# A change to a kernel

A Trainium2 kernel in raw Bass. Each change is traced through the code before it is run; then its result is given, and at the end why.

## The inputs

The reference program's inputs, by name, type and shape:

~~~text
L0_attn_x: float32 [8, 512, 128]
L0_attn_wq: float32 [1024, 128]
L0_attn_wk: float32 [256, 128]
L0_attn_wv: float32 [256, 128]
L0_attn_wo: float32 [128, 1024]
L0_attn_q_norm_w: float32 [64]
L0_attn_k_norm_w: float32 [64]
L0_ffn_router_w: float32 [8, 128]
L0_ffn_w1: float32 [8, 128, 256]
L0_ffn_w2: float32 [8, 256, 128]
L0_c: float32 [8, 128]
L0_wmod: float32 [128, 768]
L1_attn_Wq: float32 [128, 128]
L1_attn_bq: float32 [128]
L1_attn_Wk: float32 [128, 128]
L1_attn_bk: float32 [128]
L1_attn_Wv: float32 [128, 128]
L1_attn_bv: float32 [128]
L1_attn_Wo: float32 [128, 128]
L1_attn_bo: float32 [128]
L1_ffn_W_qkv: float32 [128, 384]
L1_ffn_b_qkv: float32 [384]
L1_ffn_W_gate: float32 [128, 8]
L1_ffn_b_gate: float32 [8]
L1_ffn_W_experts: float32 [8, 128, 128]
L1_ffn_b_experts: float32 [8, 128]
L1_c: float32 [8, 128]
L1_wmod: float32 [128, 768]
~~~

## The kernel

This version passes the check below. Parts that the changes do not touch are left out, as marked.

~~~python
from contextlib import ExitStack
import concourse.bass as bass
from concourse import mybir
F32 = mybir.dt.float32
BF16 = mybir.dt.bfloat16
ALU = mybir.AluOpType
ACT = mybir.ActivationFunctionType
AX = mybir.AxisListType
P = 128
B = 8
S = 512
TB = S // P
# ... lines 13 to 155 left out
def layer_norm(nc, m, layer, part, name):
    BUFS = 4
    with ExitStack() as c:
        sb = lambda n, s, d=F32: c.enter_context(nc.sbuf_tensor(name + n, s, d))
        pb = lambda n, s: c.enter_context(nc.psum_tensor(name + n, s, F32))
# ... lines 161 to 240 left out
def wait(eng, sem, value):
    if not (isinstance(value, int) and value <= 0):
        eng.wait_ge(sem, value)
def window_attention(nc, m, a):
    with ExitStack() as c:
        sb = lambda n, s, d=F32: c.enter_context(nc.sbuf_tensor("wa_" + n, s, d))
        pb = lambda n, s: c.enter_context(nc.psum_tensor("wa_" + n, s, F32))
# ... lines 248 to 259 left out
        half = sb("half", [P, P + 2])
# ... lines 261 to 295 left out
        with nc.Block() as block:
            @block.sync
            def _(sp_):
                sp_.dma_start(half[:, :], a["c_half"]).then_inc(s_const, 16)
# ... lines 300 to 312 left out
            def _(pe):
                pe.wait_ge(s_const, 32)
                pe.wait_ge(s_zero, 3)
                def project(b, j, n):
# ... lines 317 to 323 left out
                    elif n < RQ:
                        mm = pe.matmul(o, half[:, 0:P], ksq[:, n - M0, :], start=True, stop=True)
                    elif n == RQ:
                        o = o[:, 0:TB * HEADS].rearrange("p (t par g) -> p t par g", t=TB, par=2)
                        for t in range(TB):
                            for g in range(PAIRS):
                                mm = pe.matmul(o[:, t, :, g], qsq[:, g, t * P:(t + 1) * P], half[:, P:P + 2], start=True, stop=True)
# ... lines 331 to 337 left out
                def scores(b, t, j):
                    n = TB * b + t
                    if t == 0:
                        wait(pe, s_k, b + 1)
                    wait(pe, s_mult, n)
                    pe.sem_inc(s_pass, 1)
                    for par in range(2):
                        for g in range(PAIRS):
                            for sub in range(P // SUB):
                                at = t * P + SUB * sub
                                mm = pe.matmul(sp[SUB * sub:SUB * sub + SUB, par, g * WIN:(g + 1) * WIN],
                                               q[SLOT * par:SLOT * par + SLOT, j, g, at:at + SUB],
                                               kT[SLOT * par:SLOT * par + SLOT, j, g % 2, at:at + WIN],
                                               start=True, stop=True)
                    mm.then_inc(s_S, 1)
# ... lines 353 to 372 left out
                def slot(b, t, j):
                    if attends(b):
                        scores(b, t, j)
# ... lines 376 to 502 left out
QUADS = HEADS // QUAD
# ... lines 504 to 506 left out
def project(nc, m, a, sparse):
    tag = "ps_" if sparse else "pd_"
    KINDS = 3 if sparse else 2
    with ExitStack() as c:
        sb = lambda n, s, d=F32: c.enter_context(nc.sbuf_tensor(tag + n, s, d))
        pb = lambda n: c.enter_context(nc.psum_tensor(tag + n, [P, S], F32))
# ... lines 513 to 558 left out
        with nc.Block() as blk:
            @blk.sync
            def _(sp):
                for dst, src in loads:
                    sp.dma_start(dst, src).then_inc(s_load, 16)
                def emit(b, j, pair):
# ... lines 565 to 582 left out
            def _(pool):
# ... lines 584 to 589 left out
                def emit(b, j, pair):
# ... lines 591 to 595 left out
            def _(pe):
                pe.wait_ge(s_load, 16 * len(loads))
                pe.wait_ge(s_ones, 3)
                def emit(b, j, pair):
# ... lines 600 to 635 left out
            def _(act):
# ... lines 637 to 639 left out
                def emit(b, j, pair):
# ... lines 641 to 653 left out
                    wait(act, s_wr[j], WR * pair)
# ... lines 655 to 673 left out
            def _(dve):
                dve.wait_ge(s_load, 16 * len(loads))
                dve.wait_ge(s_ones, 3)
                def emit(b, j, pair):
# ... lines 678 to 687 left out
                    wait(dve, s_vw[j], VWR * pair)
# ... lines 689 to 707 left out
                    flat = lambda x: x.rearrange("p q t i d -> p (q t i) d")
                    vh = flat(v[:, j, :, :, :, :])[:, :, 0:HD1]
                    vp = [flat(vpart[:, j, :, :, :, :])[:, :, VW * k:VW * k + HD1] for k in range(3)]
                    vr = [flat(vrest[:, j, k, :, :, :, :]) for k in range(1)]
                    dve.tensor_copy(vp[0], vh).then_inc(s_split, 1)
                    wait(dve, s_split, 3 * b + 1)
                    dve.tensor_tensor(vr[0], vh, vp[0], ALU.subtract).then_inc(s_split, 1)
                    wait(dve, s_split, 3 * b + 2)
                    dve.tensor_copy(vp[1], vr[0]).then_inc(s_split, 1)
                    wait(dve, s_split, 3 * b + 3)
                    dve.tensor_tensor(vp[2], vr[0], vp[1], ALU.subtract).then_inc(s_vp, 1)
                    wait(dve, s_y, b + 1)
                    wait(dve, s_st, b - 1)
                    dve.tensor_tensor(z[:, j, :], y_p[:, :], qkc[:, j, 0, :], ALU.mult).then_inc(s_z, 1)
                    last_part()
                    wait(dve, s_st, b + 1)
                    dve.tensor_scalar(m.sd[:, b, :].rearrange("p (h t) -> p t h", t=TB),
                                      st_p[:, 0:TB * HEADS].rearrange("p (t h) -> p t h", t=TB), 0.0, None,
                                      ALU.max).then_inc(s_var, 1)
                batches(dve, emit)
SLOTS = 16
# ... lines 729 to 735 stand in the diff
GAINS = (0.85, 0.5, 0.3)
SLOPE = 1.0 / (S * 0.3989423 * 2.718281828 ** (-Z0 * Z0 / 2))
ROUNDER = 12582912.0
FINALS = (0, 1, 1, 2, 1, 1, 2, 1, 1, 2, 1, 1, 2, 0, 0, 0)
def search_attention(nc, m, a):
    with ExitStack() as c:
        sb = lambda n, s, d=F32: c.enter_context(nc.sbuf_tensor("se_" + n, s, d))
        pb = lambda n, s: c.enter_context(nc.psum_tensor("se_" + n, s, F32))
        sem = lambda n: nc.alloc_semaphore("se_" + n)
        STAT = 6
        VALUES, SIDE_EXP, SIDE_MASK = TB * QUAD * COL, 0, 1
        score_q = sb("score_q", [P, 2, 2, S], BF16)
        score_k = sb("score_k", [P, 2, 2, S], BF16)
        stack_q = sb("stack_q", [P, 2, 2, S], BF16)
        stack_k = sb("stack_k", [P, 2, 2, 2, S], BF16)
        vq = sb("vq", [P, 2, TB, QUAD, COL])
        vpq = sb("vpq", [P, 2, TB, QUAD, COL], BF16)
        nt = sb("nt", [P, 2, TILES])
        sd = sb("sd", [P, 2, TILES])
        cs = sb("cs", [P, 2, ROUNDS, TILES])
        err = sb("err", [P, TILES])
# ... lines 757 to 774 left out
        q_sel = sb("q_sel", [P, 2, TB, P], BF16)
        score_v = sb("score_v", [P, S])
# ... lines 777 to 788 left out
        ext = sb("ext", [P, 2, TILES + 1, 1 + 8])
# ... lines 790 to 800 left out
        floor = sb("floor", [P, 2, TB, QUAD])
        neg_i = sb("neg_i", [P, P], BF16)
        drop = sb("drop", [P, 2, QUAD, S], BF16)
        w = sb("w", [P, 2, QUAD, S])
        u_sb = sb("u_sb", [P, 2, S])
        tot = sb("tot", [P, TB, QUAD, VW])
        tot2 = sb("tot2", [P, TB, QUAD, VW])
        zr = sb("zr", [P, TB, QUAD, 1])
        cb = pb("cb", [P, 2, S])
        db = pb("db", [P, 2, S])
        h_p = pb("h_p", [P, S])
        g_p = pb("g_p", [P, S])
        u_p = [pb(f"u_p{i}", [P, S]) for i in range(2)]
        (s_load, s_init, s_ld0, s_ld1, s_vld0, s_vld1, s_kl0, s_kl1, s_st0, s_st1, s_cu, s_cf0, s_cf1, s_cnt, s_big, s_nt, s_po, s_cfin, s_du, s_df0, s_df1, s_flag, s_fin, s_top,
         s_sel, s_sp, s_fl, s_hp, s_gp, s_exp, s_mk, s_pv, s_u, s_f, s_tok, s_pass, s_pass2, s_pass3, s_split2, s_wk, s_zero, s_sb, s_mu, s_qm, s_qf, s_vu, s_vcp, s_nv, s_vc, s_vk) = map(sem, (
             "load", "init", "ld0", "ld1", "vld0", "vld1", "kl0", "kl1", "st0", "st1", "cu", "cf0", "cf1", "cnt", "big", "nt", "po", "cfin", "du", "df0", "df1", "flag", "fin", "top",
             "sel", "sp", "fl", "hp", "gp", "exp", "mk", "pv", "u", "f", "tok", "pass", "pass2", "pass3", "split", "wk", "zero", "sb", "mu", "qm", "qf", "vu", "vcp", "nv", "vc", "vk"))
        s_ld, s_kl, s_vld, s_st = (s_ld0, s_ld1), (s_kl0, s_kl1), (s_vld0, s_vld1), (s_st0, s_st1)
        s_cf, s_df = (s_cf0, s_cf1), (s_df0, s_df1)
        LD, KL = 4 * 16, 6 * 16
        TOPS = 7 + 6 + 4
# ... lines 822 to 828 stand in the diff
            if isinstance(g, int) and g < 4:
                return 2 * (g - 2) + (n > 0)
            if isinstance(g, int) and g > N + 1:
                return 4 + 4 * (N - 2) + 2 * (g - N - 2) + n - 1
            return 4 + 4 * (g - 4) + n
        def half(g, u):
            n = order.index(u)
            if isinstance(g, int):
                return use(g, u) // 2, use(g, u) % 2
            return 2 + 2 * (g - 4) + n // 2, n % 2
        def to(pe, g, u):
            before, k = half(g, u)
            wait(pe, s_df[k], before)
            return db[:, k, :]
        def used(eng, g, u):
            wait(eng, s_du, use(g, u) + 1)
            return db[:, half(g, u)[1], :]
        def freed(g, u):
            return s_df[half(g, u)[1]]
        def released(eng, g, u):
            before, k = half(g, u)
            wait(eng, s_df[k], before + 1)
        scores = lambda g: not isinstance(g, int) or g < N
        counts = lambda g: not isinstance(g, int) or 1 <= g <= N
        finals = lambda g: not isinstance(g, int) or 2 <= g <= N + 1
        keys = lambda g, back: not isinstance(g, int) or 0 <= g - back < N
# ... lines 855 to 857 left out
        def steps(eng, emit, looped=B):
            for g in range(QUADS):
                emit(g, g, lambda back, g=g: (g - back) // QUADS)
            with eng.Fori(1, looped) as b:
                for r in range(QUADS):
                    emit(QUADS * b + r, r, lambda back, r=r: b + (r - back) // QUADS)
            for g in range(QUADS * looped, N + 4):
                emit(g, g % QUADS, lambda back, g=g: (g - back) // QUADS)
        def alike(r, batch, back):
            return QUADS // 2 * batch(0) + (r - back) // 2
        def rows_of(i, more=0):
            return slice(64 * (i % 2), 64 * (i % 2) + ROWS + more)
        with nc.Block() as blk:
            @blk.sync
            def _(sp):
# ... lines 873 to 885 left out
                def for_scores(b, r):
                    stacks(b, r, [(score_q[:, r % 2, :, :], 0), (score_k[:, r % 2, :, :], 2)], s_ld[r % 2])
                sp.wait_ge(s_zero, 2)
                for_scores(0, 0)
                def emit(g, r, batch):
                    p = r % 2
                    if finals(g):
# ... lines 893 to 902 left out
                    if not isinstance(g, int) or g + 1 < N:
                        wait(sp, s_cu, TILES * g)
                        wait(sp, s_vu, g)
                        sp.sem_inc(s_pass3, 1)
                        for_scores(batch(-1), (r + 1) % QUADS)
                    if finals(g):
                        released(sp, g, "T")
                        for i in range(QUAD):
                            sp.dma_start(stack_q[64 * (i % 2) + ROWS:64 * (i % 2) + ROWS + STAT, p, i // 2, :],
                                         statT[STAT * i:STAT * i + STAT, p, :]).then_inc(s_st[p], 16)
                steps(sp, emit, B - 1)
            @blk.gpsimd
            def _(pool):
                pool.memset(score_k[:, :, :, :], 0.0).then_inc(s_zero, 1)
                pool.memset(one[:, :], 1.0).then_inc(s_init, 1)
                pool.memset(sel_b[:, :, :, :, :], 0.0).then_inc(s_po, 1)
                def emit(g, r, batch):
                    n = [0]
                    base = 2 if isinstance(g, int) and g == 0 else OLD * (g - 1) + NEW * g + 1
                    par, new = (r - 1) % 2, r % 2
                    def did(ins, s_=None):
                        if s_ is None:
                            n[0] += 1
                            ins.then_inc(s_po, 1)
                        else:
                            ins.then_inc(s_, 1)
                    def wait_own():
                        wait(pool, s_po, base + n[0])
                        pool.sem_inc(s_pass, 1)
# ... lines 932 to 938 stand in the diff
                        at = slice(8 * half, 8 * half + 8)
                        wait(pool, s_cnt, COUNTS * group + TILES * rnd + 8 * half + 8)
                        wait_own()
                        did(pool.tensor_scalar(err[:, at], cs[:, k, rnd, at], 0.5, S / 2 - AIM, ALU.mult, ALU.add))
                        wait_own()
                        did(pool.tensor_tensor(sq[:, at], err[:, at], err[:, at], ALU.mult))
                        did(pool.tensor_tensor(move[:, at], err[:, at], sd[:, k, at], ALU.mult))
                        wait_own()
                        did(pool.tensor_scalar(far[:, at], sq[:, at], 12.96, -SLOPE * GAINS[rnd], ALU.is_gt, ALU.mult))
                        wait_own()
                        did(pool.tensor_tensor(err[:, at], move[:, at], far[:, at], ALU.mult))
                        wait_own()
                        step = pool.tensor_tensor(nt[:, k, at], nt[:, k, at], err[:, at], ALU.add)
                        if rnd < ROUNDS - 2:
                            did(step, s_nt)
                        else:
                            did(step)
                            wait_own()
                            did(pool.tensor_scalar(level[:, k, at], nt[:, k, at], -1.0, None, ALU.mult), s_nt)
                    def fold(x, last):
                        for w_ in (8, 4, 2):
# ... lines 960 to 964 left out
                    def choose():
# ... lines 966 to 995 left out
                        did(pool.tensor_scalar(ext[:, par, TILES, 0:1], nt_v[:, :], -1.0, None, ALU.mult))
                        did(pool.tensor_scalar(low[:, par, :], nt[:, par, :], 0.0, None, ALU.is_ge))
                        did(pool.tensor_scalar(ext[:, par, 0:TILES, 0], nt[:, par, :], -1.0, None, ALU.mult))
                    def join():
                        wait(pool, s_qm, g)
                        wait_own()
                        did(pool.tensor_tensor(q_sel[0:HALF, :, 0:2, :], q_sel[0:HALF, :, 0:2, :], q_sel[0:HALF, :, 2:4, :], ALU.add))
                        wait_own()
                        did(pool.tensor_tensor(q_sel[0:HALF, :, 0, :], q_sel[0:HALF, :, 0, :], q_sel[0:HALF, :, 1, :], ALU.add), s_qf)
                    def close():
                        wait(pool, s_vc, g)
                        wait_own()
                        did(pool.tensor_scalar(err_v[:, :], cs_v[:, :], -0.5, S / 2 - AIM, ALU.mult, ALU.add))
                        did(pool.tensor_scalar(count[:, par, TILES:], cs_v[:, :], -0.5, S / 2 + 0.25, ALU.mult, ALU.add))
                        wait_own()
                        did(pool.tensor_tensor(sq_v[:, :], err_v[:, :], err_v[:, :], ALU.mult))
                        did(pool.tensor_scalar(count[:, par, :], count[:, par, :], ROUNDER, -ROUNDER, ALU.add, ALU.add))
                        wait_own()
                        did(pool.tensor_scalar(ok_v[:, :], sq_v[:, :], 12.96, None, ALU.is_le))
                        wait_own()
                        did(pool.tensor_tensor(solved[:, par, :], sel[:, :], ok_v[:, 0:1].to_broadcast([P, TILES]), ALU.mult))
                        wait_own()
# ... lines 1018 to 1043 stand in the diff
                        wait_own()
# ... lines 1045 to 1053 stand in the diff
                    assert n[0] == have, (n[0], have)
                pool.tensor_copy(sd[:, 0, :], m.sd[:, 0, 0:TILES]).then_inc(s_po, 1)
                pool.wait_ge(s_po, 2)
                pool.tensor_scalar(nt[:, 0, :], sd[:, 0, :], -Z0, None, ALU.mult).then_inc(s_nt, 1)
                steps(pool, emit)
            @blk.tensor
            def _(pe):
                pe.wait_ge(s_load, 16 * 10)
                pe.wait_ge(s_init, 1)
                def emit(g, r, batch):
                    def values(ch, back):
                        q, qr = g - back, (r - back) % 2
                        if ch == 0:
                            wait(pe, s_u, 2 * q)
                            wait(pe, s_vld[qr], 32 * (alike(r, batch, back) + 1))
                        wait(pe, s_exp, TILES * q + 4 * ch + 4)
                        for i in range(QUAD):
                            pe.matmul(u_p[0][COL * i:COL * i + COL, :], vq[:, qr, ch, i, :], w[:, ch % 2, i, :],
                                      start=(ch == 0), stop=(ch == TB - 1))
                        for i in range(QUAD):
                            mm = pe.matmul(u_p[1][COL * i:COL * i + COL, :], vpq[:, qr, ch, i, :], drop[:, ch % 2, i, :],
                                           start=(ch == 0), stop=(ch == TB - 1))
                        mm.then_inc(s_pv, 1)
                    tile = 0
                    for s in range(SLOTS):
                        if scores(g):
                            if s == 0:
                                wait(pe, s_ld[r % 2], LD * (alike(r, batch, 0) + 1))
# ... lines 1082 to 1089 stand in the diff
                        if finals(g) and s == 0:
                            o = to(pe, g, "flag")
                            wait(pe, s_cfin, g - 1)
                            pe.matmul(o[0:1, 0:TILES], one[:, :], fail[:, r % 2, :], start=True, stop=False)
                            pe.matmul(o[0:1, 0:TILES], one[:, :], low[:, r % 2, :], start=False, stop=True).then_inc(s_du, 1)
                        if s == LAG + 2 and ends(g):
                            values(TB - 1, 4)
                        back, k = unit(s)
                        if keys(g, back):
                            q = (r - back) % 2
                            ch, i = k // QUAD, k % QUAD
                            at = slice(ch * P, (ch + 1) * P)
                            if k == 0:
                                wait(pe, s_kl[q], KL * (alike(r, batch, 3) + 1))
                                wait(pe, s_st[q], 64 * (alike(r, batch, 3) + 1))
                            wait(pe, s_mk, TILES * (g - back) + k)
                            pe.matmul(g_p[:, :], stack_k[rows_of(i, STAT), q, SIDE_MASK, i // 2, at],
                                      stack_q[rows_of(i, STAT), q, i // 2, :], start=True, stop=True).then_inc(s_gp, 1)
                        back, k = late(s)
                        if keys(g, back):
                            q = (r - back) % 2
                            ch, i = k // QUAD, k % QUAD
                            at = slice(ch * P, (ch + 1) * P)
                            wait(pe, s_exp, TILES * (g - back) + k)
                            wait(pe, s_mk, TILES * (g - back) + k + 1)
                            pe.matmul(h_p[:, :], neg_i[:, :], drop[:, ch % 2, i, :], start=True, stop=False)
                            pe.matmul(h_p[:, :], stack_k[rows_of(i, STAT), q, SIDE_EXP, i // 2, at],
# ... lines 1117 to 1139 stand in the diff
                                wait(pe, s_u, 2 * (g - 3))
                                for t in range(TB):
                                    mm = pe.transpose(o[:, t * P:(t + 1) * P], u_sb[:, k, t * P:(t + 1) * P], m.ident[:, :])
                                mm.then_inc(s_du, 1)
                        if s == 14 and finals(g):
                            o = to(pe, g, "T").bitcast(BF16)
                            wait(pe, s_sp, g - 1)
                            for t in range(TB):
                                mm = pe.transpose(o[0:QUAD * STAT, t * P:(t + 1) * P],
                                                  stat_part[:, t, :, :, :].rearrange("p i k j -> p (i k j)"), m.ident_b[:, :])
                            mm.then_inc(s_du, 1)
                steps(pe, emit)
            @blk.scalar
            def _(act):
                def emit(g, r, batch):
                    def tally(group, p, n):
# ... lines 1156 to 1171 stand in the diff
                        if s < EARLY:
                            if counts(g):
                                for k in range(PACE):
                                    tally(g - 1, (r - 1) % 2, PACE * (SLOTS - EARLY + s) + k)
                        elif scores(g):
                            for k in range(PACE):
                                tally(g, r % 2, PACE * (s - EARLY) + k)
                        back, k = late(s)
                        if keys(g, back):
                            ch, i = k // QUAD, k % QUAD
# ... lines 1182 to 1188 stand in the diff
                            act.activation(side_v[:, :], score_v[:, :], ACT.Sign, bias=level_v[:, 0:1], scale=-1.0,
                                           accum_out=cs_v[:, 0:1]).then_inc(s_vc, 1)
                        if s == 15 and finals(g):
                            q = r % 2
                            wait(act, s_sp, g - 1)
                            wait(act, s_tok, g - 3)
                            act.activation(floor[:, q, :, :], stat[:, q, :, :, 1], ACT.Exp).then_inc(s_fl, 1)
                steps(act, emit)
            @blk.vector
            def _(dve):
                dve.memset(score_q[:, :, :, :], 0.0).then_inc(s_zero, 1)
                dve.wait_ge(s_load, 16 * 10)
                SUMS_AT = LAG + 4
                def carry():
                    dve.sem_inc(s_pass2, 1)
                def copy(g, p, j):
                    wait(dve, s_cu, TILES * g + j + 1)
                    carry()
                    dve.tensor_scalar(score[:, p, j, :], cb[:, j % 2, :], 1.0, LOW, ALU.mult, ALU.max,
                                      accum_out=rmax[:, p, j:j + 1]).then_inc(s_cf[j % 2], 1)
                def middle(g, r, batch, general):
                    q = r % 2
                    base = (TILES + 1) * (g - 2)
                    def eight(j):
                        wait(dve, s_wk, TILES * (g - 2) + j + 1)
                        carry()
                        dve.max(ext[:, q, j, 1:9], work[:, j % 8, :]).then_inc(s_fin, 1)
                    def take_out(j):
                        n = [0]
                        def did(ins):
                            n[0] += 1
                            ins.then_inc(s_top, 1)
# ... lines 1221 to 1227 stand in the diff
                            if k < 6:
                                wait_own()
                                did(dve.match_replace(score[:, q, j, :], top[:, k, :], score[:, q, j, :], LOW))
                        wait_own()
                        last = KEEP - 1 - 48
                        did(dve.tensor_copy(ext[:, q, j, 0:2], top[:, 6, last:last + 2]))
                        did(dve.memset(count[:, q, j:j + 1], float(KEEP)))
                        n[0] += 2
                        dve.sem_inc(s_top, 2)
                    tile = 0
                    for s in range(1, 13):
                        for _ in range(FINALS[s]):
                            eight(tile)
                            if general:
                                flag = dve.value_load(flags[0:1, 1 + tile:2 + tile], min_val=0, max_val=2 * P)
                                with dve.If(flag > 0):
                                    take_out(tile)
                                with dve.Else():
                                    dve.sem_inc(s_top, TOPS)
                                wait(dve, s_top, TOPS * (TILES * (g - 2) + tile + 1))
                            if scores(g):
                                copy(g, q, tile)
                            tile += 1
# ... lines 1251 to 1258 stand in the diff
                        return
                    ch, i = k // QUAD, k % QUAD
                    wait(dve, s_gp, TILES * (g - back) + k + 1)
                    wait(dve, s_pv, TB * (g - back) + ch - 1)
                    dve.tensor_scalar(drop[:, ch % 2, i, :], g_p[:, :], 0.0, None, ALU.is_lt).then_inc(s_mk, 1)
                def emit(g, r, batch):
                    q = r % 2
                    masks(g, 0)
                    if not finals(g):
                        tile = 0
                        for s in range(1, 13):
                            for _ in range(FINALS[s] if scores(g) else 0):
                                copy(g, q, tile)
                                tile += 1
# ... lines 1273 to 1278 stand in the diff
                            n[0] += 1
                            ins.then_inc(s_sel, 1)
                        def wait_own():
                            wait(dve, s_sel, 11 * (g - 2) + n[0])
                        o = used(dve, g, "flag")
                        dve.tensor_copy(flags[:, 1:], o[0:1, 0:TILES]).then_inc(s_flag, 1)
                        dve.tensor_reduce(flags[:, 0:1], o[0:1, 0:TILES], AX.X, ALU.max).then_inc(freed(g, "flag"), 1)
                        released(dve, g, "flag")
                        wait_own()
                        for k in range(2):
                            wait(dve, s_cf[k], TILES // 2 * (g - 1))
                        at = (r - 2) % QUADS * TILES
                        did(dve.tensor_tensor(largest[:, :], rmax[:, q, :], m.mean[:, batch(2), at:at + TILES], ALU.add))
                        wait_own()
# ... lines 1293 to 1306 stand in the diff
                                              count[:, q, :].unsqueeze(2).to_broadcast([P, TILES + 1, 9]), ALU.add))
                        wait_own()
                        did(dve.scalar_tensor_tensor(pick[:, 1, :, :], pick[:, 0, :, :], KEEP - 0.25, ext[:, q, :, :], ALU.is_gt, ALU.mult))
                        wait_own()
                        did(dve.scalar_tensor_tensor(pick[:, 2, :, :], pick[:, 0, :, :], KEEP + 1.25, pick[:, 1, :, :], ALU.is_lt, ALU.mult))
                        wait_own()
                        did(dve.tensor_reduce(thr[:, :], pick[:, 2, :, :], AX.X, ALU.add))
                        wait_own()
                        did(dve.tensor_tensor(thr_plain[:, :], thr[:, 0:TILES], plain[:, q, :], ALU.mult))
                        wait_own()
                        did(dve.scalar_tensor_tensor(thr_all[:, :], solved[:, q, :], thr[:, TILES:], thr_plain[:, :], ALU.mult, ALU.add))
                        wait_own()
                        st, sr = stat[:, q, :, :, :], stat_rest[:, :, :, :]
                        wait(dve, s_fl, g - 3)
                        dve.tensor_scalar(stat[:, q, :, :, 0].rearrange("p t i -> p i t"), thr_all[:, :].rearrange("p (i t) -> p i t", t=TB),
                                          -0.5, None, ALU.mult).then_inc(s_sel, 1)
                        dve.tensor_scalar(stat[:, q, :, :, 1].rearrange("p t i -> p i t"), largest[:, :].rearrange("p (i t) -> p i t", t=TB),
                                          0.0, -1.0, ALU.max, ALU.mult).then_inc(s_sel, 1)
                        n[0] += 2
                        wait_own()
                        if not isinstance(g, int) or g >= 3:
                            wait(dve, s_du, use(g - 1, "T") + 1)
                        pt = [stat_part[:, :, :, :, k] for k in range(3)]
                        did(dve.tensor_copy(pt[0], st))
                        wait_own()
                        did(dve.tensor_tensor(sr, st, pt[0], ALU.subtract))
                        wait_own()
                        dve.tensor_copy(pt[1], sr).then_inc(s_split2, 1)
# ... lines 1335 to 1351 stand in the diff
                        wait(dve, s_st[q], 64 * alike(r, batch, 2))
                        dve.tensor_copy(statT[:, q, :], o[0:QUAD * STAT, 0:S]).then_inc(freed(g, "T"), 1)
                def sums(g):
                    wait(dve, s_pv, TB * (g - 3))
                    if not isinstance(g, int) or g >= 5:
                        wait(dve, s_du, use(g - 1, "F1") + 1)
                    dve.tensor_copy(u_sb[:, 0, :], u_p[0][:, :]).then_inc(s_u, 1)
                    dve.tensor_copy(u_sb[:, 1, :], u_p[1][:, :]).then_inc(s_u, 1)
                def finish(g, r, batch):
                    n = [0]
                    q = (r - 4) % QUADS
                    def did(ins):
                        n[0] += 1
                        ins.then_inc(s_f, 1)
                    def wait_own():
                        wait(dve, s_f, 4 * (g - 4) + n[0])
                    parts = lambda x: x.rearrange("p (t i c) -> p t i c", t=TB, i=QUAD)
                    uT = parts(used(dve, g, "F0"))
                    mT = parts(used(dve, g, "F1"))
                    did(dve.tensor_copy(tot[:, :, :, :], mT[:, :, :, 0:VW]))
                    wait_own()
# ... lines 1373 to 1375 left out
                    released(dve, g, "F1")
# ... lines 1377 to 1381 left out
                    released(dve, g, "F0")
# ... lines 1383 to 1389 left out
def dense_attention(nc, m, a):
    with ExitStack() as c:
        sb = lambda n, s, d=F32: c.enter_context(nc.sbuf_tensor("dn_" + n, s, d))
        pb = lambda n, s: c.enter_context(nc.psum_tensor("dn_" + n, s, F32))
# ... lines 1394 to 1415 left out
        N = B * QUADS
        maxima = lambda g: not isinstance(g, int) or g < N
        turns = lambda g: not isinstance(g, int) or 1 <= g <= N
        keys = lambda g: not isinstance(g, int) or 2 <= g <= N + 1
        ends = lambda g: not isinstance(g, int) or g >= 3
        def steps(eng, emit, looped=B):
            for g in range(QUADS):
                emit(g, g, lambda back, g=g: (g - back) // QUADS)
            with eng.Fori(1, looped) as b:
                for r in range(QUADS):
                    emit(QUADS * b + r, r, lambda back, r=r: b + (r - back) // QUADS)
            for g in range(QUADS * looped, N + 3):
                emit(g, g % QUADS, lambda back, g=g: (g - back) // QUADS)
        def alike(r, batch, back):
            return QUADS // 2 * batch(0) + (r - back) // 2
        def rows_of(i, more=0):
            return slice(64 * (i % 2), 64 * (i % 2) + ROWS + more)
        with nc.Block() as blk:
            @blk.sync
            def _(sp):
# ... lines 1436 to 1447 left out
                def emit(g, r, batch):
                    odd = (r - 1) % 2
                    if not isinstance(g, int) or g + 1 < N:
# ... lines 1451 to 1465 left out
            def _(pe):
                pe.wait_ge(s_load, 16 * 8)
                def emit(g, r, batch):
                    def values(ch, back):
                        q, qr = g - back, (r - back) % 2
                        if ch == 0:
                            wait(pe, s_u, q)
                            wait(pe, s_vld[qr], 16 * (alike(r, batch, back) + 1))
# ... lines 1474 to 1478 left out
                    for s in range(SLOTS8):
# ... lines 1480 to 1509 left out
                        if s == 6 and ends(g):
                            wait(pe, s_u, g - 2)
                            if not isinstance(g, int) or g <= N:
# ... lines 1513 to 1624 left out
def experts(nc, m, a, gelu):
    tag = "ge_" if gelu else "li_"
    layer = 0 if gelu else 1
    with ExitStack() as c:
        sb = lambda n, s, d=F32: c.enter_context(nc.sbuf_tensor(tag + n, s, d))
        pb = lambda n, s: c.enter_context(nc.psum_tensor(tag + n, s, F32))
# ... lines 1631 to 1948 left out
def constants():
# ... lines 1950 to 1962 left out
    half = np.zeros((P, P + 2), np.float32)
    for i in range(2):
        half[HD0 * i:HD0 * (i + 1), HD0 * i:HD0 * (i + 1)] = 1.0 / HD0
        half[HD0 * i:HD0 * (i + 1), P + i] = 1.0 / HD0
    out["c_half"] = half
# ... lines 1968 to 1993 left out
~~~

## The check

Each version is built for the chip and then run in the instruction-level simulator with its race detector on. The run must end, and the outputs must be finite and agree with the reference within bounds. A version can fail by a data race, a semaphore race, a deadlock, NaN or inf, wrong values, a read of memory that it has not written, or a refusal by the build. The simulator fills memory that was never written with NaN and refuses most reads of bytes that still belong to an earlier tile.

## Change 1, to the kernel above

~~~diff
--- before.py
+++ after.py
@@ -729,7 +729,8 @@
 TILES = QUAD * TB
 ROUNDS = 3
 COUNTS = ROUNDS * TILES
-EARLY = 12
+EARLY = 8
+MASK_AT, SCORE_AT, TALLY_AT = 10, 12, 14
 PACE = COUNTS // SLOTS
 Z0 = 1.33
 AIM = KEEP - 3.5
@@ -822,7 +823,7 @@
         N = B * QUADS
         LAG = 1
         HALF = 64 + ROWS
-        OLD, NEW = 47, 6
+        OLD, NEW = 42, 11
         order = ["flag", "F0", "F1", "T"]
         def use(g, u):
             n = order.index(u)
@@ -932,7 +933,7 @@
                     def under(j, back):
                         group = g - back
                         wait(pool, s_cnt, COUNTS * group + COUNTS - TILES + j + 1)
-                        wait(pool, s_fin, (TILES + 1) * group + j - 7 if j >= 8 else (TILES + 1) * (group - 1) + 8 + j + 1)
+                        wait(pool, s_fin, (TILES + 1) * group + j - 6 if j >= 8 else (TILES + 1) * (group - 1) + 8 + j + 2)
                         pool.sem_inc(s_pass, 1)
                         pool.tensor_tensor(work[:, j % 8, :], side[:, j, :], score[:, (r - back) % 2, j, :], ALU.mult).then_inc(s_wk, 1)
                     def update(group, k, rnd, half):
@@ -1018,26 +1019,19 @@
                         did(pool.tensor_scalar(plain[:, par, :], solved[:, par, :], -1.0, 1.0, ALU.mult, ALU.add))
                         wait_own()
                         did(pool.tensor_tensor(fail[:, par, :], wide[:, :], plain[:, par, :], ALU.mult), s_cfin)
-                        wait(pool, s_fin, (TILES + 1) * (g - 1))
                         pool.sem_inc(s_pass, 1)
                         pool.tensor_tensor(score_v[:, :], side_v[:, :], score_v[:, :], ALU.mult).then_inc(s_vk, 1)
-                    if finals(g):
-                        for j in range(8, 12):
-                            under(j, 2)
-                    if counts(g):
-                        update(g - 1, par, 0, 1)
-                    if finals(g):
-                        for j in range(12, 14):
-                            under(j, 2)
+                    def unders(js, back):
+                        if finals(g) if back == 2 else counts(g):
+                            for j in js:
+                                under(j, back)
                     if counts(g):
                         update(g - 1, par, 1, 0)
-                    if finals(g):
-                        for j in range(14, 16):
-                            under(j, 2)
+                    unders((8, 9), 2)
                     if counts(g):
                         update(g - 1, par, 1, 1)
-                        for j in range(8):
-                            under(j, 1)
+                    unders(range(10, 16), 2)
+                    unders((0,), 1)
                     if scores(g) and not (isinstance(g, int) and g == 0):
                         wait_own()
                         did(pool.tensor_copy(sd[:, new, :], m.sd[:, batch(0), r * TILES:(r + 1) * TILES]))
@@ -1045,9 +1039,15 @@
                         did(pool.tensor_scalar(nt[:, new, :], sd[:, new, :], -Z0, None, ALU.mult), s_nt)
                     if counts(g):
                         choose()
+                    unders((1, 2), 1)
+                    if counts(g):
                         join()
                     if scores(g):
                         update(g, new, 0, 0)
+                    unders((3, 4, 5), 1)
+                    if scores(g):
+                        update(g, new, 0, 1)
+                    unders((6, 7), 1)
                     if counts(g):
                         close()
                     have = (OLD if counts(g) else 0) + (NEW if scores(g) else 0) - (isinstance(g, int) and g == 0)
@@ -1082,8 +1082,6 @@
                             for _ in range(FINALS[s]):
                                 i, t = tile // TB, tile % TB
                                 wait(pe, s_cf[tile % 2], TILES // 2 * g + tile // 2)
-                                if tile == 0:
-                                    wait(pe, s_vcp, g - 1)
                                 pe.matmul(cb[:, tile % 2, :], score_q[rows_of(i), r % 2, i // 2, t * P:(t + 1) * P],
                                           score_k[rows_of(i), r % 2, i // 2, :], start=True, stop=True).then_inc(s_cu, 1)
                                 tile += 1
@@ -1117,23 +1115,24 @@
                                       stack_q[rows_of(i, STAT), q, i // 2, :], start=False, stop=True).then_inc(s_hp, 1)
                             if i == 2 and ch >= 1:
                                 values(ch - 1, back)
-                        if s == 13 and counts(g):
-                            for k in range(2):
-                                wait(pe, s_cf[k], TILES // 2 * (g + 1 if scores(g) else N))
-                            wait(pe, s_vcp, g - 1)
+                        if s == MASK_AT and counts(g):
+                            if finals(g):
+                                released(pe, g, "flag")
                             wait(pe, s_sb, 2 * g)
                             for pair in range(2):
                                 for t in range(TB):
-                                    mm = pe.matmul(cb[0:HALF, pair, t * P:(t + 1) * P],
+                                    mm = pe.matmul(db[0:HALF, pair, t * P:(t + 1) * P],
                                                    sel_b[:, pair, t, :, :].rearrange("p h c -> p (h c)")[:, 0:HALF], m.ident_b[:, :],
                                                    start=True, stop=True)
                             mm.then_inc(s_mu, 1)
-                        if s == 14 and counts(g):
+                        if s == SCORE_AT and counts(g):
                             wait(pe, s_qf, g)
                             for pair in range(2):
-                                mm = pe.matmul(cb[:, 0, :], q_sel[0:HALF, pair, 0, :], score_k[0:HALF, (r - 1) % 2, pair, :],
+                                mm = pe.matmul(db[:, 0, :], q_sel[0:HALF, pair, 0, :], score_k[0:HALF, (r - 1) % 2, pair, :],
                                                start=(pair == 0), stop=(pair == 1))
                             mm.then_inc(s_vu, 1)
+                        if s == 13 and counts(g):
+                            wait(pe, s_vcp, g)
                         if s == 13 and ends(g):
                             for k in range(2):
                                 o = to(pe, g, f"F{k}")
@@ -1156,16 +1155,14 @@
                         rnd, half, col = n // TILES, n // 8 % 2, n % TILES
                         if n % 8 == 0:
                             wait(act, s_nt, 5 * group + 1 + (2 * (rnd - 1) + half + 1 if rnd else 0))
-                        if n in (0, 8):
-                            for k in range(2):
-                                wait(act, s_cf[k], TILES // 2 * group + 4 * (half + 1))
+                        if rnd == 0:
+                            wait(act, s_cf[col % 2], TILES // 2 * group + col // 2 + 1)
                         wait(act, s_cnt, COUNTS * group + n - 1)
                         if rnd < ROUNDS - 1:
                             act.activation(junk[:, n % 2, :], score[:, p, col, :], ACT.Sign, bias=nt[:, p, col:col + 1],
                                            accum_out=cs[:, p, rnd, col:col + 1]).then_inc(s_cnt, 1)
                         else:
-                            if col % 8 == 0:
-                                wait(act, s_wk, TILES * (group - 1) + col + 8)
+                            wait(act, s_wk, TILES * (group - 1) + col + 1)
                             act.activation(side[:, col, :], score[:, p, col, :], ACT.Sign, bias=level[:, p, col:col + 1],
                                            scale=-1.0, accum_out=cs[:, p, rnd, col:col + 1]).then_inc(s_cnt, 1)
                     for s in range(SLOTS):
@@ -1182,7 +1179,7 @@
                             wait(act, s_hp, TILES * (g - back) + k + 1)
                             wait(act, s_pv, TB * (g - back) + ch - 1)
                             act.activation(w[:, ch % 2, i, :], h_p[:, :], ACT.Exp).then_inc(s_exp, 1)
-                        if s == 15 and counts(g):
+                        if s == TALLY_AT and counts(g):
                             wait(act, s_vcp, g)
                             wait(act, s_nv, g)
                             wait(act, s_vk, g - 1)
@@ -1221,7 +1218,7 @@
                         def wait_own():
                             wait(dve, s_top, TOPS * (TILES * (g - 2) + j) + n[0])
                             carry()
-                        wait(dve, s_fin, base + j + 1)
+                        wait(dve, s_fin, base + j + 2)
                         for k in range(7):
                             wait_own()
                             did(dve.max(top[:, k, :], score[:, q, j, :]))
@@ -1251,8 +1248,18 @@
                         if s == SUMS_AT and ends(g):
                             sums(g)
                         masks(g, s)
+                        extra(g, r, s)
                     if not general:
                         dve.sem_inc(s_top, TOPS * TILES)
+                def extra(g, r, s):
+                    if s == MASK_AT and counts(g):
+                        wait(dve, s_mu, g)
+                        dve.tensor_tensor(q_sel[0:HALF, :, :, :].rearrange("p a t n -> p a (t n)"), db[0:HALF, :, :],
+                                          score_q[0:HALF, (r - 1) % 2, :, :], ALU.mult).then_inc(s_qm, 1)
+                    if s == SCORE_AT and counts(g):
+                        wait(dve, s_vu, g)
+                        wait(dve, s_vk, g - 1)
+                        dve.tensor_copy(score_v[:, :], db[:, 0, :]).then_inc(s_vcp, 1)
                 def masks(g, s):
                     back, k = unit(s)
                     if not keys(g, back):
@@ -1273,6 +1280,7 @@
                             if s == SUMS_AT and ends(g):
                                 sums(g)
                             masks(g, s)
+                            extra(g, r, s)
                     if finals(g):
                         n = [0]
                         def did(ins):
@@ -1293,14 +1301,14 @@
                         wait(dve, s_flag, g - 1)
                         wait(dve, s_cfin, g - 1)
                         carry()
+                        wait(dve, s_vk, g - 1)
+                        carry()
+                        dve.max(ext[:, q, TILES, 1:9], score_v[:, :]).then_inc(s_fin, 1)
                         any_flag = dve.value_load(flags[0:1, 0:1], min_val=0, max_val=2 * P)
                         with dve.If(any_flag > 0):
                             middle(g, r, batch, True)
                         with dve.Else():
                             middle(g, r, batch, False)
-                        wait(dve, s_vk, g - 1)
-                        carry()
-                        dve.max(ext[:, q, TILES, 1:9], score_v[:, :]).then_inc(s_fin, 1)
                         wait(dve, s_fin, (TILES + 1) * (g - 1))
                         wait(dve, s_top, TOPS * TILES * (g - 1))
                         did(dve.tensor_tensor(pick[:, 0, :, :], ranks[:, :].unsqueeze(1).to_broadcast([P, TILES + 1, 9]),
@@ -1335,17 +1343,9 @@
                         wait(dve, s_split2, g - 1)
                         dve.tensor_tensor(pt[2], sr, pt[1], ALU.subtract).then_inc(s_sp, 1)
                     masks(g, 13)
-                    if counts(g):
-                        wait(dve, s_mu, g)
-                        dve.tensor_tensor(q_sel[0:HALF, :, :, :].rearrange("p a t n -> p a (t n)"), cb[0:HALF, :, :],
-                                          score_q[0:HALF, (r - 1) % 2, :, :], ALU.mult).then_inc(s_qm, 1)
                     if ends(g):
                         finish(g, r, batch)
                     masks(g, 14)
-                    if counts(g):
-                        wait(dve, s_vu, g)
-                        wait(dve, s_vk, g - 1)
-                        dve.tensor_copy(score_v[:, :], cb[:, 0, :]).then_inc(s_vcp, 1)
                     masks(g, 15)
                     if finals(g):
                         o = used(dve, g, "T").bitcast(BF16)
~~~

### Trace

1. Hunks in order.
 - Constants: `EARLY` 12 to 8; slots `MASK_AT`=10, `SCORE_AT`=12, `TALLY_AT`=14.
 - `OLD, NEW` 47, 6 to 42, 11 (base for `s_po`).
 - `under`: both `s_fin` thresholds up by one (`work`).
 - Pool: `close` loses its `s_fin` wait; unders and updates are re-dealt; `update(.., 0, 1)` moves from the next trip into the same trip (`s_nt`, `s_wk`, `s_cnt`).
 - PE: the tile-0 `s_vcp` wait goes; mask and score matmuls move from `cb` at 13/14 to `db` at 10/12; `s_vcp` is awaited at 13.
 - ACT: per-column `s_cf` and `s_wk` waits; `side_v` tally at slot 14.
 - DVE: `take_out` threshold +1; `extra` reads `db` inside the slot loop; the `score_v` max goes ahead of `middle`.

2. Counts on Pool. `update` with rnd 0 makes five `did` to `s_po` (err, sq, move, far, err); its step goes to `s_nt`. Moving one such update gives 47-5=42 and 6+5=11. For g=0, `have` = 11-1 = 10 and base is 2, so `s_po` ends at 12; g=1 has base 42*0+11*1+1=12. Agreed. At g=N+1 the base would be off by 11, but only `under` runs there and it calls no `wait_own`. Closed.

3. `s_nt`. Order for group g: initial, (0,0), (0,1) in trip g, then (1,0), (1,1) in trip g+1 ahead of the next initial. That is five per group in the order `5 * group + 1 + ...` expects. Round 1 half 0 (n=16) waits 5g+2, which `update(g,0,0)` supplies; n=24 waits 5g+3, from `update(g,0,1)`. Closed.

4. `s_fin`. The max on `score_v` is now first, so `eight(j)` leaves the value 17(g-2)+2+j. For j>=8 `under` needs `eight(j-8)`: 17*group+j-6, as written. For j<8 it needs `eight(j+8)` of the group before: 17(group-1)+10+j, as written; group 0 gives at most 0, which `wait` skips. `take_out` wants base+j+2. The total 17(g-1) is unchanged. All four agree.

5. `db` banks. Halves 0 and 1 take one bank each, [P,S] of fp32. For g>=4 flag and F1 use half 0, F0 and T half 1. Does the mask matmul at slot 10 overwrite something unread?
 - Half 0: `released(pe, g, "flag")` follows the DVE reduce; `to(pe, g, "flag")` had already waited for F1 of g-1.
 - Half 1 holds T of g-1, and no `s_df[1]` wait is written. Is this a race? `unit`'s body is left out, but `wait(pe, s_st[q], 64 * ...)` at k==0 of back 3 concerns group g-3, whose statistics are T of trip g-1. SP posts that `s_st` only after `released(sp, g, "T")`. `LAG` = 1 and the `values(TB - 1, 4)` call at `LAG + 2` fit k==0 at slot 1, ahead of slot 10. The flag reduce also stands after T's copy in DVE's queue, which the Trainium skill's PSUM page describes as strict FIFO. Closed on this reading.
 - g=1 and 2: T is first made at g=2, so nothing is unread.

6. The other end of `db`. `extra` reads both halves (`s_qm`); Pool `join` waits `s_qm` and posts `s_qf`; PE waits `s_qf` before writing half 0; DVE copies it (`s_vcp`). PE waits `s_vcp` g at slot 13 before F0/F1; that line stands above the `ends(g)` block. For g=1 the same line protects flag of g=2. T at slot 14 comes later still. No bank is touched by two engines at once. `cb` now serves only score tiles, so dropping its `s_vcp` waits exposes nothing. The multiply has one PSUM and one SBUF input, which the PSUM page allows.

7. `score_v`. DVE max of trip g reads it after `s_vk` g-1; `extra` writes it at slot 12. The max posts `s_fin`, `under(0,1)` waits 17(g-2)+10, then Pool reaches `choose`, which precedes the mask that DVE awaits by `s_mu`; the copy therefore follows the read. ACT reads after `s_vcp` g; Pool multiplies after `s_vc` g. `solved`, `plain` and `count` of slot `par` were last read by DVE in trip g-1. `s_vc` g follows `s_vcp` g, issued by DVE after that trip. Closed. `ext` in `choose`, same slot, follows `under(8..15,2)` waits on DVE trip g.

8. Operands of the next trip. SP loads group g+1 into slot (g-1)%2, which the mask multiply (`score_q`) and score matmul (`score_k`) read in trip g. `wait(sp, s_vu, g)` follows both reads. `q_sel` is rewritten only after PE's previous read, since DVE waited `s_vu` g-1. Closed.

9. Deadlock, middle trip. Tiles done by DVE after slots 1..12: 1,2,4,5,6,8,9,10,12,13,14,16. ACT slots 0..7 run n=24..47 of g-1; slots 8..15 run n=0..23 of g.
 - Pool `update(g-1,1,0)` needs count 24, reached in trip g-1. `under(8,9)` need `eight(0)`, `eight(1)`, whose inputs Pool made in trip g-1. `update(g-1,1,1)` needs n=31, ACT slot 2; that tally needs only earlier updates.
 - ACT column 15 (n=47, slot 7) needs `under(15)`, hence `eight(7)`, DVE slot 6. DVE there needs PE slot 6, which through `s_exp` needs ACT's earlier Exp slots. No cycle.
 - `under(0,1)` needs `eight(8)`, DVE slot 7, then the new `nt` releases ACT slot 8 and `choose` runs. PE slot 10 waits `s_sb`, DVE slot 10 waits `s_mu`. `choose` is partly left out; printed prerequisites are ACT slot 2 and DVE slot 7.
 - `under(1,2)` need `eight(9)`, `eight(10)`, slots 8 and 9; `join` needs DVE slot 10; PE slot 12 needs `s_qf`. Nothing later is asked for.
 - `update(g,0,0)` needs n=7 (ACT slot 10). `under(3,4,5)` need up to `eight(13)`, slot 11. `update(g,0,1)` needs n=15, ACT slot 13, whose column is copied in DVE slot 12. DVE's wait there for `s_vu` needs only `join`, already past.
 - `under(6,7)` need `eight(15)`, slot 12; `close` needs ACT slot 14, which needs `s_vcp` from DVE slot 12.
 - PE slot 13 waits `s_vcp`; its unit there needs masks up to slot 12, issued before `extra`. Closed.

10. First and last trips. g=0: counts false, ACT tallies 0..23 with both rnd-0 updates in the same Pool trip. g=1: finals false, so DVE takes the plain loop, where `extra` is called for every slot 1..12. g=N: `middle` calls `extra` in both branches of the If, and no copies run. g=N+1: Pool does `under(8..15,2)` only, DVE eats all sixteen. Consistent.

11. `side` and `score`. ACT rewrites `side[col]` after `s_wk` 16(group-1)+col+1; Pool's unders run in column order, 8..15 of g-2 then 0..7 of g-1, so the count names the right column. In round 0 `s_cf[col % 2]` >= 8*group+col//2+1 is exactly that column's copy, and later rounds follow. `copy` overwrites `score` only after `eight` of that tile.

12. Weighing: the riskiest new access is the mask matmul into half 1 of `db`, closed by the PE wait on `s_st` behind `released(sp, g, "T")`. The arithmetic per group is unaltered, so values should hold. The residue is unseen parts of `choose` and `unit`. Forecast: the version passes.

Verdict before the run: it passes the check (chance of passing: 85 in 100).

### Result

The version passed the check. It also gave the right result on a Trainium2 chip.

## Why change 1 passed

A near version failed with a data race:

~~~text
RaceCondition: Single-core race (core 0)
READ(se_score_v) without proper synchronization with prior op WRITE(se_score_v) which is DVE instruction #1036, but this READ is only synchronized with DVE instructions through #1031.
Prior Instruction I-16517 : DVE TensorCopy wait:S[se_vk]>=1 out=[dt.float32@se_score_v_set:[[512, 128], [1, 512]]] in=[dt.float32@se_db_set:[[1024, 128], [1, 512]]]  update:S[se_vcp]++1
Current Instruction I-16522 : DVE Max out=[dt.float32@se_ext_set+145:[[306, 128], [1, 8]]] in=[dt.float32@se_score_v_set:[[512, 128], [1, 512]]]  update:S[se_fin]++1
~~~

From that version to this one:

~~~diff
--- before.py
+++ after.py
@@ -934,5 +934,5 @@
                         group = g - back
                         wait(pool, s_cnt, COUNTS * group + COUNTS - TILES + j + 1)
-                        wait(pool, s_fin, (TILES + 1) * group + j - 7 if j >= 8 else (TILES + 1) * (group - 1) + 8 + j + 1)
+                        wait(pool, s_fin, (TILES + 1) * group + j - 6 if j >= 8 else (TILES + 1) * (group - 1) + 8 + j + 2)
                         pool.sem_inc(s_pass, 1)
                         pool.tensor_tensor(work[:, j % 8, :], side[:, j, :], score[:, (r - back) % 2, j, :], ALU.mult).then_inc(s_wk, 1)
@@ -1020,5 +1020,4 @@
                         wait_own()
                         did(pool.tensor_tensor(fail[:, par, :], wide[:, :], plain[:, par, :], ALU.mult), s_cfin)
-                        wait(pool, s_fin, (TILES + 1) * (g - 1))
                         pool.sem_inc(s_pass, 1)
                         pool.tensor_tensor(score_v[:, :], side_v[:, :], score_v[:, :], ALU.mult).then_inc(s_vk, 1)
@@ -1220,5 +1219,5 @@
                             wait(dve, s_top, TOPS * (TILES * (g - 2) + j) + n[0])
                             carry()
-                        wait(dve, s_fin, base + j + 1)
+                        wait(dve, s_fin, base + j + 2)
                         for k in range(7):
                             wait_own()
@@ -1303,4 +1302,7 @@
                         wait(dve, s_cfin, g - 1)
                         carry()
+                        wait(dve, s_vk, g - 1)
+                        carry()
+                        dve.max(ext[:, q, TILES, 1:9], score_v[:, :]).then_inc(s_fin, 1)
                         any_flag = dve.value_load(flags[0:1, 0:1], min_val=0, max_val=2 * P)
                         with dve.If(any_flag > 0):
@@ -1308,7 +1310,4 @@
                         with dve.Else():
                             middle(g, r, batch, False)
-                        wait(dve, s_vk, g - 1)
-                        carry()
-                        dve.max(ext[:, q, TILES, 1:9], score_v[:, :]).then_inc(s_fin, 1)
                         wait(dve, s_fin, (TILES + 1) * (g - 1))
                         wait(dve, s_top, TOPS * TILES * (g - 1))
~~~

The easiest place to break was `score_v`. The change moves `dve.tensor_copy(score_v[:, :], db[:, 0, :])` from behind the finals work into `extra`, which `middle` calls at slot 12. In trip g, `score_v` still holds the masked product that Pool's `close` made in trip g-1, and `dve.max(ext[:, q, TILES, 1:9], score_v[:, :])` must take it first. In the old kernel the copy stood after that max.

The near version kept the max behind `middle`. Its message shows `I-16517`, the copy with `S[se_vk]>=1` (so g = 2), ahead of `I-16522`, the Max. The read was synchronized only through DVE instruction #1031, while the copy is #1036. By the code the fault exceeds a missing wait: the copy had already replaced the earlier group's product, so a wait alone would give the maximum of the wrong group's scores (not run).

Here `wait(dve, s_vk, g - 1)` and the max stand before `middle`. The later overwrite is ordered too: the max posts `s_fin`; `unders((1, 2), 1)` waits for a count that includes it; then `join` posts `s_qf`, PE posts `s_vu`, and the copy waits for `s_vu`. The `s_fin` thresholds rise by one because this max now comes first. The deciding rule is in the code and the message: a buffer's last reader precedes its next writer, and the two are ordered, here by a chain of semaphores.

The trace in hindsight. The forecast was right. One clause of step 5 is too wide: by `use`, at g > N+1 F0 takes half 0 and F1 half 1; this is harmless, since `counts(g)` is false there and no mask matmul runs. Step 7 decided it: the max waits `s_vk`, and Pool's wait for 17(g-2)+10 counts it before the copy can run. Step 4's thresholds recount correctly: base+j+2, and at most 0 for group 0. Step 12 ranked half 1 of `db` as riskiest, whereas the near run shows `score_v` order was the fragile place. Steps 5, 7 and 9 rested partly on the left-out `unit` and `choose`; for step 7 the printed `join`, `s_qf`, `s_vu` path suffices. The pass settles the doubts over `db` half 1 and deadlock for this build in the simulator; the chip run gave the right result.

To carry over. When a write to a single buffer moves earlier into a loop body, check that the previous contents' last reader moves ahead of it as well, and recount every threshold on the semaphore which that reader increments.
